# A change to a kernel

A Trainium2 kernel in raw Bass. Each change is traced through the code before it is run; then its result is given, and at the end why.

## The inputs

From the reference program:

~~~python
kernel_name = 'mk_lm_tower_d2_tok_ids1024_r4_09b19f'
~~~

The reference program's inputs, by name, type and shape:

~~~text
x: int32 [2, 1024]
L0_tok_W0: float32 [8000, 512]
L0_tok_W1: float32 [512, 256]
L0_attn_w_qkv: float32 [768, 256]
L0_attn_w_proj: float32 [256, 256]
L0_attn_b_proj: float32 [256]
L0_ffn_router_w: float32 [8, 256]
L0_ffn_router_b: float32 [8]
L0_ffn_gate_up_w: float32 [8, 512, 256]
L0_ffn_gate_up_b: float32 [8, 512]
L0_ffn_down_w: float32 [8, 256, 256]
L0_ffn_down_b: float32 [8, 256]
L1_attn_Wq: float32 [256, 256]
L1_attn_Wk: float32 [256, 256]
L1_attn_Wv: float32 [256, 256]
L1_attn_Wo: float32 [256, 256]
L1_ffn_w1: float32 [1024, 256]
L1_ffn_b1: float32 [1024]
L1_ffn_w2: float32 [256, 1024]
L1_ffn_b2: float32 [256]
~~~

## The kernel

This version passes the check below. Parts that the changes do not touch are left out, as marked.

~~~python
from contextlib import ExitStack
import concourse.bass as bass
from concourse import mybir
F32 = mybir.dt.float32
F32R = mybir.dt.float32r
BF16 = mybir.dt.bfloat16
I32 = mybir.dt.int32
U32 = mybir.dt.uint32
ALU = mybir.AluOpType
ACT = mybir.ActivationFunctionType
AX = mybir.AxisListType
P = 128
# ... lines 13 to 15 left out
def lm_tower(nc, ids, W0, w1_tok, wqkv0, wproj0, bproj0, router_w, router_b, expert_w, gate_up_b,
# ... lines 17 to 19 left out
    D = out.shape[1]
    B = 2
    TB = NT // B
    T = TB * P
    KT = KD // P
    KC = D // P
    H, HD = 16, 16
    G = H // 4
    NG = B * G
# ... lines 29 to 36 left out
    NC_ = T // 512
    NS = len(STRIPS)
    UNITS = [(m, heads) for m in range(NS) for heads in (((0, 1, 2, 3),) if STRIPS[m][2] <= 256 else ((0, 1), (2, 3)))]
    NU = len(UNITS)
    OF_STRIP = [[u for u in range(NU) if UNITS[u][0] == m] for m in range(NS)]
    LAST = {qc: max(m for m, s in enumerate(STRIPS) if s[0] == qc) for qc in range(QC)}
    scratch = nc.dram_tensor("qk_parts", (2, 2, 3, B * D, T), BF16, kind="Internal").ap()
    with ExitStack() as ctx:
# ... lines 45 to 54 left out
        h = sb("h", [P, NT, D])
        w1t_sb = sb("w1t_sb", [P, KT, D])
        wqkv_sb = [sb(f"wqkv_sb{n}", [P, KC, 3 * D]) for n in range(2)]
        wproj_sb = [sb(f"wproj_sb{n}", [P, KC, D]) for n in range(2)]
        bproj_sb = sb("bproj_sb", [P, D])
# ... lines 60 to 64 left out
        dnb_sb = sb("dnb_sb", [NE, D])
        w1T = [sb(f"w1T{n}", [P, KC, HC * P], F32R) for n in range(2)]
        w2T = [sb(f"w2T{n}", [P, HC, D], F32R) for n in range(2)]
        b1_sb = sb("b1_sb", [P, HC])
        b2_sb = sb("b2_sb", [P, D])
# ... lines 70 to 90 left out
        def embed_phase():
            with ExitStack() as scope:
                rows = sb("rows", [P, TB, KD], scope=scope)
                rowsT = sb("rowsT", [P, 2, KD], scope=scope)
                raw_w1 = sb("raw_w1", [P, HC, D], scope=scope)
                raw_w2 = sb("raw_w2", [P, KC, HC * P], scope=scope)
                sgn_w1 = sb("sgn_w1", [P, HC, D], scope=scope)
# ... lines 98 to 105 left out
                def _(sp):
                    sp.dma_start(ids_sb[:], ids).then_inc(w_in["ids"], 16)
                    sp.dma_start(w1t_sb[:], w1_tok).then_inc(w_in["tok"], 16)
                    sp.dma_start(raw_w1[:], w1).then_inc(w_in["mlp"], 16)
                    sp.dma_start(raw_w2[:], w2).then_inc(w_in["mlp"], 16)
                    sp.dma_start(wqkv_sb[0][:], wqkv0).then_inc(w_in["qkv0"], 16)
                    for dst, src in ((wqkv_sb[1], wqkv1), (wproj_sb[0], wproj0), (wproj_sb[1], wproj1),
                                     (rw_sb, router_w), (gub_sb, gate_up_b), (dnb_sb, down_b),
                                     (b1_sb, b1)):
                        sp.dma_start(dst[:], src).then_inc(w_in["rest"], 16)
                    for dst, src in ((bproj_sb, bproj0), (rb_sb, router_b), (b2_sb, b2)):
                        sp.dma_start(dst[:], src.to_broadcast((P, src.shape[1]))).then_inc(w_in["rest"], 16)
                @block.gpsimd
                def _(pool):
# ... lines 120 to 132 left out
                    for b in range(B):
                        for t in range(TB):
                            pool.wait_ge(rows_T, 1 + b * (t + 1))
                            nc.gpsimd.indirect_dma_start(
                                rows[:, t, :], None, W0,
                                bass.IndirectOffsetOnAxis(ap=idc[:, b * TB + t:b * TB + t + 1], axis=0),
# ... lines 139 to 144 left out
                def _(dve):
# ... lines 146 to 151 left out
                    nc.vector.tensor_scalar(tok_scale[:], idf[:], 0.0, float(D) ** 0.5, ALU.not_equal,
# ... lines 153 to 164 left out
                    nc.vector.tensor_scalar(alpha[:, 0:HC], alpha[:, 0:HC], 1.0 / D, None,
# ... lines 166 to 192 left out
                def _(pe):
                    pe.wait_ge(const_made, 1 + 9)
                    pe.wait_ge(w_in["tok"], 1 + 16)
                    with pe.Fori(0, B) as b:
                        for t in range(TB + 1):
# ... lines 198 to 204 left out
                            if t >= 1:
                                pe.wait_ge(rows_Tc, 1 + TB * b + t)
                                pe.wait_ge(h_ready, 1 + TB * b + max(t - 2, 0))
                                for k in range(KT):
                                    last = nc.tensor.matmul(ps[:, 2 + (t - 1) % 2, 0:D],
# ... lines 210 to 222 left out
                def _(act):
                    act.wait_ge(ids_ready, 1 + 1)
                    with act.Fori(0, B) as b:
                        for t in range(TB + 1):
# ... lines 227 to 231 left out
                            if t >= 1:
                                act.wait_ge(emb_done, 1 + TB * b + t)
                                plain(act)
                                nc.scalar.activation(h[:, b * TB + t - 1, :], ps[:, 2 + (t - 1) % 2, 0:D], ACT.Copy,
                                                     scale=tok_scale[:, bass.ds(b * TB + t - 1, 1)]).then_inc(h_ready, 1)
# ... lines 237 to 258 left out
        def ln_scalar(act, n, dst):
            for c in range(NC_):
                for k in range(KC):
                    act.wait_ge(xn_T, 1 + 4 * n + KC * c + k + 1)
                    plain(act)
                    nc.scalar.activation(dst(k, c), ps[:, KC * c + k, :], ACT.Copy).then_inc(xT_done, 1)
# ... lines 265 to 280 left out
        qk_out = [sem("qk_out0"), sem("qk_out1")]
        NF = 2 * KC * NC_
        SCALE = HD ** -0.5
        def qkv_phase(layer, v_all, stacks):
            with ExitStack() as scope:
                xn = sb(f"xn{layer}", [P, TB, D], scope=scope)
                xT = sb(f"xT{layer}", [P, B, KC, T], scope=scope)
                splits = sb(f"splits{layer}", [P, 2, 3, 512], BF16, scope=scope)
                rest = sb(f"rest{layer}", [P, 2, 512], scope=scope)
                block = scope.enter_context(nc.Block())
                def factor(u):
                    return SCALE if u < NF // 2 else 1.0
                n0, m0 = B * 2 * layer, B * layer
                @block.vector
                def _(dve):
                    for b in range(B):
                        ln_vector(dve, n0 + b, b, xn)
                    with dve.Fori(0, B) as b:
                        m = b + m0
                        for u in range(NF):
                            dve.wait_ge(qk_hi, 1 + NF * m + u + 1)
                            nc.vector.scalar_tensor_tensor(rest[:, u % 2, :], ps[:, 4 + u % 2, :], factor(u),
                                                           splits[:, u % 2, 0, :], ALU.mult,
                                                           ALU.subtract).then_inc(qk_r, 1)
                            dve.wait_ge(qk_r, 1 + NF * m + u + 1)
                            nc.vector.tensor_copy(splits[:, u % 2, 1, :], rest[:, u % 2, :]).then_inc(qk_mid, 1)
                            dve.wait_ge(qk_mid, 1 + NF * m + u + 1)
                            nc.vector.tensor_tensor(splits[:, u % 2, 2, :], rest[:, u % 2, :], splits[:, u % 2, 1, :],
                                                    ALU.subtract).then_inc(qk_lo, 1)
                @block.scalar
                def _(act):
                    def transposed(b):
                        ln_scalar(act, n0 + b, lambda k, c: xT[:, b, k, c * 512:(c + 1) * 512])
                    def qk_high(b):
                        m = m0 + b
                        for u in range(NF):
                            act.wait_ge(qk_ps, 1 + NF * m + u + 1)
                            act.wait_ge(qk_out[u % 2], 1 + 16 * (NF // 2 * m + u // 2))
                            nc.scalar.activation(splits[:, u % 2, 0, :], ps[:, 4 + u % 2, :], ACT.Copy,
                                                 scale=factor(u)).then_inc(qk_hi, 1)
                    def v_out(b):
                        for t in range(TB):
                            act.wait_ge(v_ps, 1 + TB * (m0 + b) + t + 1)
                            nc.scalar.activation(v_all[:, t, b * D:(b + 1) * D], ps[:, 6 + t % 2, 0:D],
                                                 ACT.Copy).then_inc(v_done, 1)
                    ln_deviation(act, n0)
                    transposed(0)
                    ln_deviation(act, n0 + 1)
                    qk_high(0)
                    transposed(1)
                    v_out(0)
                    qk_high(1)
                    v_out(1)
                @block.tensor
                def _(pe):
                    def qk(b):
                        m = m0 + b
                        pe.wait_ge(xT_done, 1 + 4 * (n0 + b + 1))
                        for u in range(NF):
                            qk, f, c = u // 4, u // 2 % 2, u % 2
                            pe.wait_ge(qk_r, 1 + max(NF * m + u - 1, 0))
                            for k in range(KC):
                                last = nc.tensor.matmul(ps[:, 4 + u % 2, :],
                                                        wqkv_sb[layer][:, k, qk * D + f * P:qk * D + (f + 1) * P],
                                                        xT[:, b, k, c * 512:(c + 1) * 512],
                                                        start=(k == 0), stop=(k == KC - 1))
                            last.then_inc(qk_ps, 1)
                    def v(b):
                        for t in range(TB):
                            pe.wait_ge(v_done, 1 + max(TB * (m0 + b) + t - 1, 0))
                            for k in range(KC):
                                last = nc.tensor.matmul(ps[:, 6 + t % 2, 0:D], xT[:, b, k, t * P:(t + 1) * P],
                                                        wqkv_sb[layer][:, k, 2 * D:3 * D],
                                                        start=(k == 0), stop=(k == KC - 1))
                            last.then_inc(v_ps, 1)
                    if layer == 0:
                        pe.wait_ge(w_in["qkv0"], 1 + 16)
                    else:
                        pe.wait_ge(w_in["rest"], 1 + 16 * 10)
                    ln_tensor(pe, n0, xn)
                    qk(0)
                    ln_tensor(pe, n0 + 1, xn)
                    v(0)
                    qk(1)
# ... lines 365 to 380 stand in the diff
                        pool.wait_ge(w_in["rest"], 1 + 16 * 10)
                        with pool.Fori(0, B) as b:
                            pool.wait_ge(xn_done, 1 + TB * (b + 1))
                            for t in range(TB):
                                nc.gpsimd.tensor_tensor(h[:, b * TB + t, :], h[:, b * TB + t, :], bproj_sb[:],
                                                        ALU.add).then_inc(res_bias, 1)
        stack_in = [[sem(f"stack_in{n}{i}") for i in range(3)] for n in range(2)]
        vg_made, vg_ready = sem("vg_made"), sem("vg_ready")
        pv_done, oT_done, o_ps, dsum_done, rden_done, attn_done = (
            sem(n) for n in ("pv_done", "oT_done", "o_ps", "dsum_done", "rden_done", "attn_done"))
        def load_stack(sp, layer, it, i, stacks):
            for qk, parts in ((0, Q_PARTS), (1, K_PARTS)):
                for r, part in enumerate(parts):
                    src = scratch[layer, qk, part, bass.ds(it * CW, CW), :]
                    sp.dma_start(stacks[r * HD:(r + 1) * HD, i, qk, :, :],
                                 src.rearrange("(j d) t -> d j t", d=HD)).then_inc(stack_in[layer][i], 16)
        def make_vg(pool, layer, vg):
            nc.gpsimd.memset(vg[:], 0.0).then_inc(vg_made, 1)
            pool.wait_ge(vg_made, 1 + 2 * layer + 1)
            nc.gpsimd.memset(vg[:, :, :, :, HD:HD + 1], 1.0).then_inc(vg_made, 1)
            pool.wait_ge(vg_made, 1 + 2 * layer + 2)
        def copy_values(it, i, vg, v_all):
            nc.gpsimd.tensor_copy(vg[:, i, :, :, 0:HD], v_all[:, :, bass.ds(it * CW, CW)].rearrange(
                "p t (j d) -> p t j d", j=4)).then_inc(vg_ready, 1)
        def place(u, j):
            m, heads = UNITS[u]
            col = heads.index(j) * (STRIPS[m][2] if len(heads) == 4 else 512)
            return col // 512, col % 512
        def filled(buf, u):
            m, heads = UNITS[u]
            cols = STRIPS[m][2]
            return buf[:, 0:2, 0:cols] if len(heads) == 2 else buf[:, 0:4 * cols // 512, :]
        def pe_scores(first_bank, u, stack, rows_):
            m, heads = UNITS[u]
            qc, i, cols = STRIPS[m]
            diag = i >= 4 * qc
            q0 = qc * 512 + 512 - cols
            for j in heads:
                bank, col = place(u, j)
                last = nc.tensor.matmul(ps[:, first_bank + bank, col:col + cols],
                                        stack[0:rows_, 1, j, i * P:(i + 1) * P], stack[0:rows_, 0, j, q0:q0 + cols],
                                        start=True, stop=not diag)
                if diag:
                    last = nc.tensor.matmul(ps[:, first_bank + bank, col:col + P], identb[:], mask_kq[:],
                                            start=False, stop=True)
            return last
        def ready_strip(u):
            return [m for m in range(NS) if u == OF_STRIP[m][-1]]
        def pe_values(pe, n, m, bank, vg, prob):
            qc, i, cols = STRIPS[m]
            if m == 0:
                pe.wait_ge(vg_ready, 1 + n + 1)
            if i == 0:
                pe.wait_ge(oT_done, 1 + QC * n + qc)
            for j in range(4):
                u = [u for u in OF_STRIP[m] if j in UNITS[u][1]][0]
                half, col = place(u, j)
                last = nc.tensor.matmul(ps[32 * j:32 * j + 32, bank, 512 - cols:512], vg[:, i, j, :],
                                        prob(u)[:, half, col:col + cols], start=(i == 0), stop=(m == LAST[qc]))
            last.then_inc(pv_done, 1)
        def act_sums(act, n, qc, bank, oT):
            act.wait_ge(pv_done, 1 + NS * n + LAST[qc] + 1)
            act.wait_ge(o_ps, 1 + QC * n + qc)
            nc.scalar.activation(oT[:], ps[:, bank, :], ACT.Copy).then_inc(oT_done, 1)
        def pe_token_major(pe, n, qc, bank, oT):
            pe.wait_ge(oT_done, 1 + QC * n + qc + 1)
            pe.wait_ge(attn_done, 1 + QC * n + qc)
            for i in range(4):
                last = nc.tensor.transpose(ps[:, bank, i * P:(i + 1) * P], oT[:, i * P:(i + 1) * P], ident[:])
            last.then_inc(o_ps, 1)
        def dve_norm(dve, layer, n, it, qc, bank, dsum, rden, attn):
            o = ps[:, bank, :].rearrange("p (i j c) -> p i j c", i=4, j=4)
            dve.wait_ge(o_ps, 1 + QC * n + qc + 1)
            nc.vector.tensor_scalar(dsum[:], o[:, :, :, HD], 1e-9 if layer == 0 else 0.0, None,
                                    ALU.add).then_inc(dsum_done, 1)
            dve.wait_ge(dsum_done, 1 + QC * n + qc + 1)
            nc.vector.reciprocal(rden[:], dsum[:]).then_inc(rden_done, 1)
            dve.wait_ge(rden_done, 1 + QC * n + qc + 1)
            nc.vector.tensor_tensor(
                attn[:, qc * 4:qc * 4 + 4, bass.ds(it * CW, CW)].rearrange("p i (j d) -> p i j d", j=4), o[:, :, :, 0:HD],
                rden[:].rearrange("p i (j o) -> p i j o", o=1).to_broadcast((P, 4, 4, HD)),
                ALU.mult).then_inc(attn_done, 1)
        def turn(step, lag, after):
            return [qc for qc in range(QC) if step == OF_STRIP[LAST[qc]][-1] + lag + after]
        def reach(n):
            return 1 + (max(n, 0) if isinstance(n, int) else n)
        def values_used(n, u, size):
            if u >= size:
                return NS * n + UNITS[u - size][0] + 1
            return 0 if isinstance(n, int) and n == 0 else NS * (n - 1) + UNITS[u - size + NU][0] + 1
        def over_groups(eng, per, tail, step):
            def rest(it, rnd, i, last):
                for s in range(tail, NU):
                    step(it, rnd, i, s)
                for s in range(tail):
                    if not last:
                        step(it + 1, rnd + (i + 1) // per, (i + 1) % per, s)
                    step(it, rnd, i, NU + s)
            for s in range(tail):
                step(0, 0, 0, s)
            rounds = (NG - 2) // per
            with eng.Fori(0, rounds) as rnd:
                for i in range(per):
                    rest(per * rnd + i, rnd, i, False)
            for it in range(per * rounds, NG):
                rest(it, it // per, it % per, it == NG - 1)
        sc_ps, cap_done, e_done, ln_done, mx_done = (
            sem(n) for n in ("sc_ps", "cap_done", "e_done", "ln_done", "mx_done"))
        sq_done = {e: sem(f"sq_{e}") for e in ("pool", "dve", "act")}
        SQ = ["pool" for u in range(NU)]
        def count(flags, u=NU - 1):
            return sum(1 for x in flags[:u + 1] if x)
        def softplus_attention(v_all, stacks, attn):
            LAG, NP = 7, 10
            TAIL = NP + 1
            with ExitStack() as scope:
                probs = sb("soft_probs", [P, NP, 2, 512], scope=scope)
                soft = sb("soft", [P, 3, 2, 512], scope=scope)
                vg = sb("vg0", [P, 3, TB, 4, 32], scope=scope)
                oT = sb("oT0", [P, 512], scope=scope)
                dsum = sb("dsum0", [P, 4, 4], scope=scope)
                rden = sb("rden0", [P, 4, 4], scope=scope)
                block = scope.enter_context(nc.Block())
                def ring(i, u):
                    return (NU * i + u) % 3
                def sc(i, u):
# ... lines 507 to 515 stand in the diff
                    def step(it, rnd, i, s):
                        if s == 0:
                            pe.wait_ge(stack_in[0][i], 1 + 16 * 12 * (rnd + 1))
                        if s < NU:
                            pe.wait_ge(mx_done, reach(NU * it + s - 2))
                            pe_scores(2 * ring(i, s), s, stacks[:, i], KR).then_inc(sc_ps, 1)
                        v = s - LAG
                        for m in ready_strip(v):
                            for e in ("pool", "dve", "act"):
                                if e in [SQ[u] for u in OF_STRIP[m]]:
                                    own = [x == e for x in SQ]
                                    pe.wait_ge(sq_done[e], 1 + count(own) * it + count(own, v))
                            pe_values(pe, it, m, 6, vg[:, i], lambda u: probs[:, u % NP])
                        for qc in turn(s, LAG, 2):
                            pe_token_major(pe, it, qc, 7, oT)
                    over_groups(pe, 3, TAIL, step)
                @block.scalar
                def _(act):
                    act.preload_act_table_set("natural_log_exp_and_others")
                    def step(it, rnd, i, s):
                        if s < NU:
                            x = filled(soft[:, ring(i, s)], s)
                            act.wait_ge(cap_done, 1 + NU * it + s + 1)
                            nc.scalar.activation(x, x, ACT.Exp).then_inc(e_done, 1)
                            act.wait_ge(e_done, 1 + NU * it + s + 1)
                            nc.scalar.activation(x, x, ACT.Ln, bias=1.0).then_inc(ln_done, 1)
                        v = s - 4
                        if 0 <= v < NU and SQ[v] == "act":
                            pr = filled(probs[:, v % NP], v)
                            act.wait_ge(mx_done, 1 + NU * it + v + 1)
                            nc.scalar.activation(pr, pr, ACT.Square).then_inc(sq_done["act"], 1)
                        for qc in turn(s, LAG, 0):
                            act_sums(act, it, qc, 6, oT)
                    over_groups(act, 3, TAIL, step)
                @block.vector
                def _(dve):
                    def step(it, rnd, i, s):
                        if s < NU:
                            dve.wait_ge(sc_ps, 1 + NU * it + s + 1)
                            nc.vector.tensor_scalar(filled(soft[:, ring(i, s)], s), sc(i, s), CAP, None,
                                                    ALU.min).then_inc(cap_done, 1)
                        v = s - 1
                        if 0 <= v < NU:
                            pr = filled(probs[:, v % NP], v)
                            x = filled(soft[:, ring(i, v)], v)
                            dve.wait_ge(ln_done, 1 + NU * it + v + 1)
                            dve.wait_ge(pv_done, 1 + values_used(it, v, NP))
                            nc.vector.tensor_tensor(pr, sc(i, v), x, ALU.max).then_inc(mx_done, 1)
                            if SQ[v] == "dve":
                                dve.wait_ge(mx_done, 1 + NU * it + v + 1)
                                nc.vector.tensor_tensor(pr, pr, pr, ALU.mult).then_inc(sq_done["dve"], 1)
                        for qc in turn(s, LAG, 3):
                            dve_norm(dve, 0, it, it, qc, 7, dsum, rden, attn)
                    over_groups(dve, 3, TAIL, step)
                @block.gpsimd
                def _(pool):
                    make_vg(pool, 0, vg)
                    for i in range(2):
                        copy_values(i, i, vg, v_all)
                    def step(it, rnd, i, s):
                        if s < NU and SQ[s] == "pool":
                            pr = filled(probs[:, s % NP], s)
                            pool.wait_ge(mx_done, 1 + NU * it + s + 1)
                            nc.gpsimd.tensor_tensor(pr, pr, pr, ALU.mult).then_inc(sq_done["pool"], 1)
                        if s == TAIL and not (isinstance(it, int) and it >= NG - 2):
                            pool.wait_ge(pv_done, 1 + NS * it)
                            copy_values(it + 2, (i + 2) % 3, vg, v_all)
                    over_groups(pool, 3, TAIL, step)
        at_ps, at_done, proj_ps, proj_done = sem("at_ps"), sem("at_done"), sem("proj_ps"), sem("proj_done")
        def proj_phase(layer, attn):
            with ExitStack() as scope:
                attnT = sb(f"attnT{layer}", [P, 2, KC, 512], scope=scope)
                block = scope.enter_context(nc.Block())
                NQ = NT // 4
                @block.tensor
                def _(pe):
                    for n in range(NQ + 1):
                        if n < NQ:
                            for k in range(KC):
                                pe.wait_ge(at_done, 1 + KC * (NQ * layer + max(n - 1, 0)))
                                for i in range(4):
                                    b, t = n * 4 // TB, n * 4 % TB + i
                                    src = attn[:, t, b * D + k * P:b * D + (k + 1) * P]
                                    last = nc.tensor.transpose(ps[:, KC * (n % 2) + k, i * P:(i + 1) * P], src, ident[:])
                                last.then_inc(at_ps, 1)
                        if n >= 1:
                            pe.wait_ge(at_done, 1 + KC * (NQ * layer + n))
                            for i in range(4):
                                t = (n - 1) * 4 + i
                                pe.wait_ge(proj_done, 1 + NT * layer + max(t - 3, 0))
                                for k in range(KC):
                                    last = nc.tensor.matmul(ps[:, 4 + t % 4, 0:D],
                                                            attnT[:, (n - 1) % 2, k, i * P:(i + 1) * P],
                                                            wproj_sb[layer][:, k, :], start=(k == 0), stop=(k == KC - 1))
                                last.then_inc(proj_ps, 1)
                @block.scalar
                def _(act):
                    for n in range(NQ):
                        for k in range(KC):
                            act.wait_ge(at_ps, 1 + KC * (NQ * layer + n) + k + 1)
                            act.wait_ge(proj_ps, 1 + NT * layer + 4 * max(n - 1, 0))
# ... lines 617 to 619 left out
                def _(dve):
                    for t in range(NT):
                        dve.wait_ge(proj_ps, 1 + NT * layer + t + 1)
                        nc.vector.tensor_tensor(h[:, t, :], h[:, t, :], ps[:, 4 + t % 4, 0:D],
# ... lines 624 to 635 left out
        WC = GUC + 2 * D
        def products(dst, lhs, rhs, n_k, stop=True):
            terms = [(k, a, b) for k in range(n_k) for a, b in ((0, 0), (1, 0), (0, 1))]
            for n, (k, a, b) in enumerate(terms):
                last = nc.tensor.matmul(dst, lhs(a, k), rhs(b, k), start=(n == 0), stop=(n == len(terms) - 1))
            return last
        def over_experts(eng, hidden, down, split):
# ... lines 643 to 651 left out
            with eng.Fori(0, NE // 2 - 1) as rnd:
# ... lines 653 to 658 left out
        def experts_phase():
            with ExitStack() as scope:
                xn = sb("ffn_xn", [P, TB, D], scope=scope)
# ... lines 662 to 685 left out
                def _(sp):
                    for e in range(2):
                        sp.dma_start(raw[:, e, :], expert_w[e, :, :]).then_inc(ew_in[e], 16)
                    with sp.Fori(0, NE // 2 - 1) as rnd:
                        for par in range(2):
                            sp.wait_ge(wl_done, 1 + 2 * rnd + par + 1)
                            sp.dma_start(raw[:, par, :], expert_w[2 * rnd + par + 2, :, :]).then_inc(ew_in[par], 16)
# ... lines 693 to 708 left out
                def _(dve):
                    with dve.Fori(0, B) as b:
                        ln_vector(dve, b + B, b, xn)
                        ln_low_parts(dve, b + B, lambda k, c: x_hl[0][:, k, bass.ds(b * T + c * 512, 512)],
                                     lambda k, c: x_hl[1][:, k, bass.ds(b * T + c * 512, 512)])
# ... lines 714 to 760 left out
                    def down(e, par, c):
                        for t in range(4):
                            tile = 4 * c + t
                            dve.wait_ge(dn_ps, 1 + 4 * (NCH * e + c) + t + 1)
                            nc.vector.scalar_tensor_tensor(h[:, tile, :], ps[:, 4 + t, 0:D],
                                                           cw[:, tile, e:e + 1] if isinstance(e, int) else
                                                           cw[:, tile, bass.ds(e, 1)],
# ... lines 768 to 776 left out
                def _(act):
                    with act.Fori(0, B) as b:
                        ln_deviation(act, b + B)
                        ln_scalar(act, b + B, lambda k, c: x_hl[0][:, k, bass.ds(b * T + c * 512, 512)])
# ... lines 781 to 810 left out
                def _(pe):
                    with pe.Fori(0, B) as b:
                        pe.wait_ge(xlo_done, 1 + 4 * b)
                        ln_tensor(pe, b + B, xn)
                    pe.wait_ge(xlo_done, 1 + 8)
                    pe.wait_ge(rw_split, 1 + 2)
                    for n in range(NCH + 1):
                        if n < NCH:
                            pe.wait_ge(rT_done, 1 + max(n - 2, 0))
                            products(ps[0:NE, 4 + n % 3, :], lambda x, k: rw_hl[x][:, k, :],
                                     lambda x, k: x_hl[x][:, k, n * 512:(n + 1) * 512], KC).then_inc(rT_ps, 1)
                        if n >= 1:
                            pe.wait_ge(rT_done, 1 + n)
                            for t in range(4 * n - 4, 4 * n):
                                last = nc.tensor.transpose(ps[:, 7, t * NE:(t + 1) * NE],
                                                           rT[:, n - 1, t % 4 * P:(t % 4 + 1) * P], ident[0:NE, 0:NE])
                            last.then_inc(r_ps, 1)
                    def hidden(e, par, c):
                        if c == 0:
                            pe.wait_ge(wh_done, 1 + e + 1)
                            pe.wait_ge(wl_done, 1 + e + 1)
                        for hc in range(2):
                            pe.wait_ge(g_done, reach(2 * (NCH * e + c) + hc - 1))
                            for gu in range(2):
                                f = gu * 2 * P + hc * P
                                last = products(ps[:, 2 * hc + gu, :], lambda x, k: guw[x][:, par, k, f:f + P],
                                                lambda x, k: x_hl[x][:, k, c * 512:(c + 1) * 512], KC)
                            last.then_inc(gu_ps, 1)
                    def down(e, par, c):
                        pe.wait_ge(al_done, 1 + 2 * (NCH * e + c) + 2)
                        for t in range(4):
                            pe.wait_ge(dn_done, 1 + 4 * (NCH * e + c) + t + 1)
                            products(ps[:, 4 + t, 0:D], lambda x, k: a_hl[x][:, c % 2, k, t * P:(t + 1) * P],
                                     lambda x, k: dnw[x][:, par, k, :], 2).then_inc(dn_ps, 1)
                    hidden(0, 0, 0)
                    pe.wait_ge(cw_done, 1 + 1)
                    for n in range(NCH):
                        for t in range(4):
                            last = nc.tensor.transpose(ps[0:NE, 4 + n, t * P:(t + 1) * P], cw[:, 4 * n + t, :], ident[:])
                        last.then_inc(cwT_ps, 1)
                    for w in range(NT // 2):
                        pe.wait_ge(cwT_done, 1 + (NCH if w < 4 else w // 2 + 1))
                        pe.wait_ge(db_done, 1 + max(w - 3, 0))
                        for t in range(2):
                            last = nc.tensor.matmul(ps[:, 4 + w % 4, t * D:(t + 1) * D],
                                                    cwT[:, w // 2, (2 * (w % 2) + t) * P:(2 * (w % 2) + t + 1) * P],
                                                    dnb_sb[:], start=True, stop=True)
                        last.then_inc(db_ps, 1)
                    pe.wait_ge(db_done, 1 + NT // 2)
                    pe.sem_inc(dn_done, 4)
                    over_experts(pe, hidden, down, nothing)
        MAXES = [(j, t, k0, min(512, (t + 1) * P - k0)) for n in range(TB // 2) for j in range(4)
                 for t in (n, TB - 1 - n) for k0 in range(0, (t + 1) * P, 512)]
        NM = len(MAXES)
        M_END = 14
        def maxes_after(u):
            return range(NM * min(u, M_END) // M_END, NM * min(u + 1, M_END) // M_END)
        am_ps, am_done, am_all, mT_ps, m_step, m_out = (
            sem(n) for n in ("am_ps", "am_done", "am_all", "mT_ps", "m_step", "m_out"))
        sb_ps, p_done, ones_done = sem("sb_ps"), sem("p_done"), sem("ones_done")
        def softmax_attention(v_all, stacks, attn):
            LAG, NP = 8, 10
            MAX_BANKS = (4, 5, 7)
            TAIL = NP + 1
            with ExitStack() as scope:
                probs = sb("probs", [P, NP, 2, 512], scope=scope)
                vg = sb("vg1", [P, 3, TB, 4, 32], scope=scope)
                oT = sb("oT1", [P, 512], scope=scope)
                dsum = sb("dsum1", [P, 4, 4], scope=scope)
                rden = sb("rden1", [P, 4, 4], scope=scope)
                mx1 = sb("mx1", [P, 4, TB], scope=scope)
                mx2 = sb("mx2", [P, 4, TB], scope=scope)
                m_rest = sb("m_rest", [4 * TB, P], scope=scope)
                m_parts = sb("m_parts", [4 * TB, 3, P], BF16, scope=scope)
                block = scope.enter_context(nc.Block())
                def last(it):
                    return isinstance(it, int) and it == NG - 1
                @block.sync
                def _(sp):
                    def send_maxima(n, i):
                        sp.wait_ge(m_step, 1 + 4 * (n + 1))
                        for x in range(3):
# ... lines 893 to 900 stand in the diff
                        if it + 3 < NG:
                            sp.wait_ge(sb_ps, 1 + NU * (it + 1))
                            load_stack(sp, 1, it + 3, it % 3, stacks)
                @block.tensor
                def _(pe):
                    def maxes(n, i, units):
                        for w in units:
                            j, t, k0, keys = MAXES[w]
                            diag = k0 + keys == (t + 1) * P
                            if w == 0 and not (isinstance(n, int) and n == 0):
                                pe.wait_ge(m_step, 1 + 4 * (n - 1) + 2)
                            pe.wait_ge(am_done, reach(NM * n + w - 2))
                            bank = MAX_BANKS[w % 3]
                            scores = nc.tensor.matmul(ps[:, bank, 0:keys], stacks[0:KR, i, 0, j, t * P:(t + 1) * P],
                                                      stacks[0:KR, i, 1, j, k0:k0 + keys], start=True, stop=not diag)
                            if diag:
                                scores = nc.tensor.matmul(ps[:, bank, keys - P:keys], identb[:], mask_qk[:],
                                                          start=False, stop=True)
                            scores.then_inc(am_ps, 1)
                    def max_rows(n):
                        pe.wait_ge(am_all, 1 + n + 1)
                        nc.tensor.transpose(ps[0:4 * TB, MAX_BANKS[0], 0:P], mx1[:].rearrange("p j t -> p (j t)"),
                                            ident[:]).then_inc(mT_ps, 1)
                    pe.wait_ge(stack_in[1][0], 1 + 16 * 12)
                    maxes(0, 0, range(NM))
                    max_rows(0)
                    def step(it, rnd, i, s):
                        n = NG + it
                        if s == 0:
                            pe.wait_ge(m_out, 1 + 48 * (it + 1))
                        for qc in turn(s, LAG, 1):
                            pe_token_major(pe, n, qc, 6, oT)
                        if s < NU:
                            pe.wait_ge(p_done, reach(NU * it + s - 1))
                            pe_scores(2 * (s % 2), s, stacks[:, i], KR + 3).then_inc(sb_ps, 1)
                            if not last(it):
                                if s == 0:
                                    pe.wait_ge(stack_in[1][(i + 1) % 3], 1 + 16 * 12 * (rnd + (i + 1) // 3 + 1))
                                maxes(it + 1, (i + 1) % 3, maxes_after(s))
                        v = s - LAG
                        for m in ready_strip(v):
                            pe.wait_ge(p_done, 1 + NU * it + v + 1)
                            if STRIPS[m][1] == 0:
                                pe.wait_ge(attn_done, 1 + QC * n + STRIPS[m][0])
                            pe_values(pe, n, m, 6, vg[:, i], lambda u: probs[:, u % NP])
                        if s == M_END + 1 and not last(it):
                            max_rows(it + 1)
                    over_groups(pe, 3, TAIL, step)
                @block.scalar
                def _(act):
                    def step(it, rnd, i, s):
                        n = NG + it
                        if s < NU:
                            act.wait_ge(sb_ps, 1 + NU * it + s + 1)
                            act.wait_ge(pv_done, 1 + values_used(n, s, NP))
                            nc.scalar.activation(filled(probs[:, s % NP], s),
                                                 filled(ps[:, 2 * (s % 2):2 * (s % 2) + 2, :], s),
                                                 ACT.Exp).then_inc(p_done, 1)
                        for qc in turn(s, LAG, 0):
                            act_sums(act, n, qc, 6, oT)
                    over_groups(act, 1, TAIL, step)
                @block.vector
                def _(dve):
                    def maxes(n, units):
                        for w in units:
                            j, t, k0, keys = MAXES[w]
                            dve.wait_ge(am_ps, 1 + NM * n + w + 1)
                            if w == 0:
                                dve.wait_ge(mT_ps, 1 + n)
                            dst = (mx2 if k0 else mx1)[:, j, t:t + 1]
                            nc.vector.reduce_max(dst, ps[:, MAX_BANKS[w % 3], 0:keys], AX.X).then_inc(am_done, 1)
                    def join(n):
                        dve.wait_ge(am_done, 1 + NM * (n + 1))
                        nc.vector.tensor_tensor(mx1[:, :, 4:TB], mx1[:, :, 4:TB], mx2[:, :, 4:TB],
                                                ALU.max).then_inc(am_all, 1)
                    def parts(n):
                        dve.wait_ge(mT_ps, 1 + n + 1)
                        dve.wait_ge(m_out, 1 + 48 * n)
                        src = ps[0:4 * TB, MAX_BANKS[0], 0:P]
                        nc.vector.tensor_scalar(m_parts[:, 0, :], src, -1.0, None, ALU.mult).then_inc(m_step, 1)
# ... lines 981 to 991 left out
                    def step(it, rnd, i, s):
                        n = NG + it
                        if s < NU and not last(it):
# ... lines 995 to 1003 left out
                def _(pool):
                    nc.gpsimd.memset(stacks[KR:KR + 3, :, 1, :, :], 1.0).then_inc(ones_done, 1)
                    pool.wait_ge(ones_done, 1 + 1)
                    make_vg(pool, 1, vg)
                    for it in range(NG):
                        pool.wait_ge(pv_done, 1 + NS * (NG + max(it - 2, 0)))
# ... lines 1010 to 1013 left out
        def mlp_phase():
            with ExitStack() as scope:
                xn = sb("mlp_xn", [P, TB, D], scope=scope)
# ... lines 1017 to 1021 left out
                def _(dve):
                    with dve.Fori(0, B) as b:
                        ln_vector(dve, b + 3 * B, b, xn)
                        dve.wait_ge(hid_ps, 1 + HC * NC_ * b)
                        ln_low_parts(dve, b + 3 * B, lambda k, c: x_hl[0][:, k, c * 512:(c + 1) * 512],
                                     lambda k, c: x_hl[1][:, k, c * 512:(c + 1) * 512])
                        for c in range(NC_ + 1):
# ... lines 1029 to 1035 left out
                            if c >= 1:
                                for t in range(4):
# ... lines 1038 to 1040 left out
                                    nc.vector.tensor_tensor(h[:, w, :], h[:, w, :], ps[:, 6 + t % 2, 0:D],
                                                            ALU.add).then_inc(mo_done, 1)
                @block.gpsimd
                def _(pool):
                    with pool.Fori(0, B) as b:
                        pool.wait_ge(xn_done, 1 + TB * (b + 3 * B + 1))
# ... lines 1047 to 1050 left out
                def _(act):
                    with act.Fori(0, B) as b:
                        act.wait_ge(hid_ps, 1 + HC * NC_ * b)
                        ln_deviation(act, b + 3 * B)
                        ln_scalar(act, b + 3 * B, lambda k, c: x_hl[0][:, k, c * 512:(c + 1) * 512])
# ... lines 1056 to 1066 left out
                def _(pe):
                    with pe.Fori(0, B) as b:
                        pe.wait_ge(xlo_done, 1 + 4 * (b + B))
                        pe.wait_ge(hid_f, 1 + HC * NC_ * b)
                        ln_tensor(pe, b + 3 * B, xn)
                        pe.wait_ge(xlo_done, 1 + 4 * (b + B + 1))
                        for c in range(NC_ + 1):
# ... lines 1074 to 1078 left out
                            if c >= 1:
                                pe.wait_ge(hid_lo, 1 + (b * NC_ + c) * HC)
                                for t in range(4):
                                    pe.wait_ge(mo_done, 1 + b * TB + max(4 * (c - 1) + t - 1, 0))
                                    products(ps[:, 6 + t % 2, 0:D], lambda x, f: hT[x][:, c - 1, f, t * P:(t + 1) * P],
                                             lambda x, f: w2T[x][:, f, :], HC).then_inc(mo_ps, 1)
                @block.sync
                def _(sp):
                    with sp.Fori(0, NT) as w:
                        sp.wait_ge(mo_done, 1 + w + 1)
                        sp.dma_start(out[bass.ds(w * P, P), :], h[:, w, :]).then_inc(stored, 16)
                    sp.wait_ge(stored, 1 + 16 * NT)
        with nc.Block() as block:
            @block.sync
            def _(sp):
                for s in semaphores[0::5]:
                    sp.sem_inc(s, 1)
# ... lines 1096 to 1112 left out
        for layer in range(2):
            with ExitStack() as scope:
                v_all = attn = sb(f"v_attn{layer}", [P, TB, B * D], scope=scope)
                stacks = sb(f"stacks{layer}", [P, 3, 2, 4, T], BF16, scope=scope)
                qkv_phase(layer, v_all, stacks)
                if layer == 0:
                    softplus_attention(v_all, stacks, attn)
                else:
                    softmax_attention(v_all, stacks, attn)
                proj_phase(layer, attn)
            if layer == 0:
# ... lines 1124 to 1126 left out
def kernel(**inputs):
# ... lines 1128 to 1131 left out
    D = 256
# ... lines 1133 to 1139 left out
    dn = a["L0_ffn_down_w"].transpose(0, 2, 1).reshape(8, 2, P, D).transpose(0, 2, 1, 3).reshape(8, P, 512)
# ... lines 1141 to 1165 left out
    out = nc.dram_tensor("out", (tokens, D), F32, kind="ExternalOutput").ap()
    lm_tower(nc, *args, out)
    r = run_bass_kernel_spmd(nc, [{f"in_{k}": v for k, v in arrays.items()}], core_ids=[0])
    return r.results[0]["out"].reshape(*a["x"].shape, D)
~~~

## The check

Each version is built for the chip and then run in the instruction-level simulator with its race detector on. The run must end, and the outputs must be finite and agree with the reference within bounds. A version can fail by a data race, a semaphore race, a deadlock, NaN or inf, wrong values, a read of memory that it has not written, or a refusal by the build. The simulator fills memory that was never written with NaN and refuses most reads of bytes that still belong to an earlier tile.

## Change 1, to the kernel above

~~~diff
--- before.py
+++ after.py
@@ -365,16 +365,18 @@
                     v(1)
                 @block.sync
                 def _(sp):
-                    with sp.Fori(0, B) as b:
-                        m = b + m0
+                    for b in range(B):
+                        m = m0 + b
                         for u in range(NF):
                             qk, f, c = u // 4, u // 2 % 2, u % 2
                             sp.wait_ge(qk_lo, 1 + NF * m + u + 1)
-                            dst = scratch[layer, qk, :, bass.ds(b * D + f * P, P), c * 512:(c + 1) * 512]
+                            dst = scratch[layer, qk, :, b * D + f * P:b * D + (f + 1) * P, c * 512:(c + 1) * 512]
                             sp.dma_start(dst.rearrange("r p t -> p r t"),
                                          splits[:, u % 2, :, :]).then_inc(qk_out[u % 2], 16)
-                    for x in range(2):
-                        sp.wait_ge(qk_out[x], 1 + 16 * NF // 2 * B * (layer + 1))
+                        for x in range(2):
+                            sp.wait_ge(qk_out[x], 1 + 16 * NF // 2 * (m + 1))
+                        for it in ((0,), (1, 2))[b]:
+                            load_stack(sp, layer, it, it, stacks)
                 if layer == 0:
                     @block.gpsimd
                     def _(pool):
@@ -507,9 +509,8 @@
                     return filled(ps[:, 2 * ring(i, u):2 * ring(i, u) + 2, :], u)
                 @block.sync
                 def _(sp):
-                    for it in range(NG):
-                        if it >= 3:
-                            sp.wait_ge(sc_ps, 1 + NU * (it - 2))
+                    for it in range(3, NG):
+                        sp.wait_ge(sc_ps, 1 + NU * (it - 2))
                         load_stack(sp, 0, it, it % 3, stacks)
                 @block.tensor
                 def _(pe):
@@ -893,8 +894,6 @@
                             sp.dma_start(stacks[KR + x:KR + x + 1, i, 0, :, :].rearrange("o j (t q) -> o (j t) q", q=P),
                                          m_parts[:, x, :]).then_inc(m_out, 16)
                     sp.wait_ge(ones_done, 1 + 1)
-                    for i in range(3):
-                        load_stack(sp, 1, i, i, stacks)
                     send_maxima(0, 0)
                     for it in range(NG - 1):
                         send_maxima(it + 1, (it + 1) % 3)
~~~

### Trace

1. Hunks in order.
 - Hunk 1 (`qkv_phase`, sync): `Fori` over b becomes a Python loop. `dst` becomes a static slice of `scratch`. The drain wait on `qk_out[0]` and `qk_out[1]` moves inside the loop with count `m + 1`. New `load_stack` calls write `stacks[0:96, it]` and increment `stack_in[layer][it]`: it 0 after b=0, its 1 and 2 after b=1.
 - Hunk 2 (`softplus_attention`, sync): loads for it 0 to 2 are removed, and the loop starts at 3 with `sc_ps` waited every time.
 - Hunk 3 (`softmax_attention`, sync): the three first loads, which followed the `ones_done` wait, are removed.

2. Sizes. The output has D=256, so KC=2. Two batches and `tok_ids1024` give T=1024, which also fits the 4-transposed-pieces-per-LN count (KC*NC_=4), so NC_=2 and TB=8. `NF = 2 * KC * NC_` = 8. B*D = 512 rows of scratch. Four heads of 16 per group give CW=64, and NG = 2*4 = 8. Groups 0 to 3 are rows 0 to 255 (batch 0) and groups 4 to 7 are batch 1.

3. Static `dst`. For b=0, u=0, rows are 0:128 and columns 0:512. For b=0, u=3, f=1 and c=1 give rows 128:256, columns 512:1024. For b=1, u=7, qk=1 and rows are 384:512. These equal `bass.ds(b * D + f * P, P)`. The `qk_lo` wait at layer 0, b=1, u=0 is 1+8+0+1=10, as before. At layer 1, `m0`=2, so b=0, u=0 waits for 18, after 16 earlier increments and the base 1. The stores are unchanged.

4. Do the moved waits cover the stores? Each parity gets 4 stores of 16 per batch, or 64. The expression `16 * NF // 2 * (m + 1)` is 64*(m+1). Layer 0: 1+64 after b=0 and 1+128 after b=1. Layer 1: 1+192, then 1+256. The removed wait asked for 64*2*(layer+1), which gives 128 and 256, so the final drain is the same. Each value is the total issued so far, so it is the full count for every store.

5. Could two stores in flight on one `qk_out` blur a count? Scalar waits `qk_out[u % 2]` for 1+16*(4m+u//2) before writing `splits` again. For u=2, m=0 it waits for 17, so store 0 has landed before store 2's data exists. There is one store in flight per parity, and the drain total is exact in any case.

6. Could SP's wait inside the loop stall the others? It waits only for stores already issued, and none of these stores, once issued by SP, depends on a compute engine. Scalar's `qk_high(1)` needs 1+16*4=65 on parity 0, which those stores supply. Vector at b=1 needs `qk_hi`. Nothing that SP waits for after b=0 needs SP to issue anything later. No cycle forms.

7. Read of scratch after write. Group 0 reads `scratch[layer, qk, part, 0:64, :]` for both qk values and all parts. The writers are b=0, f=0, both c, both qk: u=0,1,4,5. All are covered by the two waits at 65. Groups 1 and 2 read rows 64:192, needing f=0 and f=1 of b=0, covered too. The Trainium skill's DMA page says that queue order does not order a read behind an earlier write but that the full semaphore count does, and here SP waits for that full count before issuing.

8. Does group 0's load race with batch 1's stores? The loads name rows 0:64, while stores at b=1 name rows 256:512 of each part. Those bytes are disjoint. A store's pattern strides over the parts, so its outer span encloses other rows, but the bytes it names do not include rows 0:64. The loads for 1 and 2 are issued once all stores of the layer have landed. Groups 3 and up load in the next phase, and group 4 onward needs batch 1's stores, drained by the b=1 wait before the block ends.

9. Is `stacks` free to be written during `qkv_phase`? It is allocated in the layer's scope before `qkv_phase` is called and outlives that scope, so `xn`, `xT`, `splits` and `rest` have other bytes. No printed line of `qkv_phase` touches `stacks`. Earlier owners of those bytes are tiles of embedding or the expert phase, whose blocks have closed. Long-lived input tiles are not scoped. The embedding phase's `raw_w1` and `raw_w2` loads are among the earlier DMAs that matter, and their consumer lines are left out. At layer 1 `xT`, written in this same phase, sits on reused scope bytes in the same way.

10. Loads may still fly when the qkv block ends. Who reads `stacks`? At layer 0, Tensor waits `stack_in[0][i]` for 1+192*(rnd+1) at s==0. Six parts times two qk values make 12 DMAs, hence 192. It 0, i 0, rnd 0 waits 193; it 1 waits 193 on semaphore 1; it 3, i 0, rnd 1 waits 385. Each semaphore receives exactly one group before that: group 3 is issued only after `sc_ps` reaches 1+NU, by which time Tensor has passed the first wait. No count can be met by mixed groups.

11. Hunk 2 reuse. It 3 waits NU*1 and overwrites slot 0 after group 0's scores complete. It 7 waits NU*5, covering group 4 in slot 1. The old condition gave the same values from it 3 on, and its 0 to 2 needed none.

12. Hunk 3: was `ones_done` guarding the removed loads? The memset writes `stacks[KR:KR + 3, :, 1, :, :]`. KR's definition is left out, but `load_stack` ends at row 6*16=96, and `pe_scores` uses `KR + 3` with three max rows, so KR is 96. The loads fill partitions 0 to 95 and the memset 96 to 98. They do not overlap in either order. The later reader of the ones rows waits `m_out` 1+48, whose DMAs SP issues after the kept `ones_done` wait, so that order stands.

13. Layer 1 readers. Tensor waits `stack_in[1][0]` for 193 before `maxes(0, 0, ...)`, and `stack_in[1][(i + 1) % 3]` at s==0 of each group but the last. For it 2 to 3, i may be 2, giving slot 0 with rnd+1+1, 385, supplied by `load_stack(sp, 1, it + 3, it % 3, stacks)` at it 0 after `sb_ps` NU. The first loads precede all of those on the same SP stream. `send_maxima(0, 0)` waits for `m_step`, which needs slot 0 loaded, now issued earlier.

14. Names and operands. `load_stack` and `stack_in` are defined after `qkv_phase` but before the layer loop calls it, so the closure resolves. `stacks` is already a parameter. `((0,), (1, 2))[b]` takes a Python int. The DMAs are plain bf16 copies with 16 outer partitions, the same patterns as before, from SP. SBUF use does not grow.

15. Weighing. No fault was found. The riskiest access is group 0's read of `scratch` while batch 1 is still being stored. It is closed by `sp.wait_ge(qk_out[x], 1 + 16 * NF // 2 * (m + 1))` together with disjoint rows. The residual doubt is a detector working on outer spans rather than bytes, and the unseen embedding lines. The forecast is a pass.

Verdict before the run: it passes the check (chance of passing: 90 in 100).

### Result

The version passed the check.

## Why change 1 passed

A near version failed with a data race:

~~~text
RaceCondition: Single-core race (core 0)
READ(stacks1) without proper synchronization with prior op WRITE(stacks1) which is Pool instruction #289, but this READ is only synchronized with Pool instructions through #288.
Prior Instruction I-10934 :  PL Memset out=[dt.bfloat16@stacks1_set+2363392:[[24576, 3], [8192, 3], [1, 4096]]] mode=Const constant=16256  update:S[ones_done]++1
Current Instruction I-8207 :  PE Matmult wait:S[p_done]>=1 out=[dt.float32@ps_set:[[4096, 128], [1, 512]]] in=[dt.bfloat16@stacks1_set:[[24576, 99], [1, 512]], dt.bfloat16@stacks1_set+4096:[[24576, 99], [1, 128]]] start_tensor_calc=True stop_tensor_calc=False tile_size=(128, 128) tile_position=(0, 0) 
~~~

From that version to this one:

~~~diff
--- before.py
+++ after.py
@@ -376,7 +376,6 @@
                         for x in range(2):
                             sp.wait_ge(qk_out[x], 1 + 16 * NF // 2 * (m + 1))
-                        if b == 0:
-                            for it in range(3):
-                                load_stack(sp, layer, it, it, stacks)
+                        for it in ((0,), (1, 2))[b]:
+                            load_stack(sp, layer, it, it, stacks)
                 if layer == 0:
                     @block.gpsimd
@@ -895,4 +894,5 @@
                             sp.dma_start(stacks[KR + x:KR + x + 1, i, 0, :, :].rearrange("o j (t q) -> o (j t) q", q=P),
                                          m_parts[:, x, :]).then_inc(m_out, 16)
+                    sp.wait_ge(ones_done, 1 + 1)
                     send_maxima(0, 0)
                     for it in range(NG - 1):
~~~

The change could most easily have broken at the `ones_done` wait in `softmax_attention`. It stood just above the three removed loads and looks like their guard. Its real job is to order Pool's ones rows before the score matmuls.

Pool writes `stacks[KR:KR + 3, :, 1, :, :]`. Tensor reads `KR + 3` rows after waiting on `m_out` for `1 + 48 * (it + 1)`. Those increments come from DMAs that SP issues in `send_maxima`. With `sp.wait_ge(ones_done, 1 + 1)` kept ahead of `send_maxima(0, 0)`, reaching `m_out` also implies that the memset has completed.

The near version lacked this line. Its message names the Pool memset I-10934, with `update:S[ones_done]++1`, against the Tensor matmul I-8207, which reads 99 partitions. Tensor was synchronized with Pool only through #288, and the memset is #289. The memset's offset is 2363392 = 96 × 24576 + 4096, so it starts on partition 96 in the key half.

The near version also loaded all three groups after b == 0. Those read rows 0 to 191, all stored in batch 0, so that difference does not explain the message. The deciding rule, from the message and the code, is that a cross-engine read needs a semaphore chain from the writer.

The trace in hindsight. The forecast was right. Step 12 decided it, tracing the chain from `ones_done` through `m_out` to the reader. Step 15 ranked the scratch read as riskier, but the near version broke at step 12's wait.

Step 9 is false in "No printed line of `qkv_phase` touches `stacks`": the added `load_stack(sp, layer, it, it, stacks)` does. Nothing else printed there does. That step's account of earlier owners, and of `xT` sitting on reused bytes, rests on left-out lines and guesses. Its list of owners is also too short for layer 1: the tiles of layer 0, `stacks0` among them, are released before `stacks1` is allocated.

Steps 10 and 12 infer six parts and KR = 96, whose definitions are left out; the message's offset and 99 rows confirm KR = 96. The recounted waits of 65, 129, 193 and 257 on each `qk_out` hold. The pass settles the simulator's doubt about outer spans and slot reuse, not the chip's.

To carry over. When first loads move to an earlier phase, check each wait that stood in front of them for a second job: here it also carried another engine's memset, through a later DMA's semaphore, to the matmul that reads those rows.
